# A change to a kernel

A Trainium2 kernel in raw Bass. Each change is traced through the code before it is run; then its result is given, and at the end why.

## The inputs

From the reference program:

~~~python
kernel_name = 'mk_seq_postln_d2_jaxref_r4_e9c903'
~~~

The reference program's inputs, by name, type and shape:

~~~text
L0_attn_x: float32 [8, 512, 256]
L0_attn_Wqkv: float32 [256, 768]
L0_attn_Wproj: float32 [256, 256]
L0_attn_bproj: float32 [256]
L0_attn_alpha: float32 [16]
L0_attn_beta: float32 [16]
L0_attn_gamma: float32 [16]
L0_attn_A: float32 [4, 32, 32]
L0_attn_Wphi1: float32 [4, 32, 16]
L0_attn_bphi1: float32 [4, 16]
L0_attn_Wphi2: float32 [4, 16, 4]
L0_attn_bphi2: float32 [4, 4]
L0_attn_Wpsi1: float32 [4, 32, 32]
L0_attn_bpsi1: float32 [4, 32]
L0_attn_ln_g: float32 [4, 32]
L0_attn_ln_b: float32 [4, 32]
L0_attn_Wpsi2: float32 [4, 32, 4]
L0_attn_bpsi2: float32 [4, 4]
L0_attn_mixing: float32 [4]
L0_attn_temp_scale: float32 []
L0_ffn_slot_query: float32 [1, 16, 256]
L0_ffn_d_Wq: float32 [256, 256]
L0_ffn_d_Wk: float32 [256, 256]
L0_ffn_d_Wv: float32 [256, 256]
L0_ffn_d_Wo: float32 [256, 256]
L0_ffn_d_bq: float32 [256]
L0_ffn_d_bk: float32 [256]
L0_ffn_d_bv: float32 [256]
L0_ffn_d_bo: float32 [256]
L0_ffn_c_Wq: float32 [256, 256]
L0_ffn_c_Wk: float32 [256, 256]
L0_ffn_c_Wv: float32 [256, 256]
L0_ffn_c_Wo: float32 [256, 256]
L0_ffn_c_bq: float32 [256]
L0_ffn_c_bk: float32 [256]
L0_ffn_c_bv: float32 [256]
L0_ffn_c_bo: float32 [256]
L0_ffn_e_ln_g: float32 [16, 256]
L0_ffn_e_ln_b: float32 [16, 256]
L0_ffn_e_W1: float32 [16, 256, 1024]
L0_ffn_e_b1: float32 [16, 1024]
L0_ffn_e_Wg: float32 [16, 256, 1024]
L0_ffn_e_bg: float32 [16, 1024]
L0_ffn_e_W2: float32 [16, 1024, 256]
L0_ffn_e_b2: float32 [16, 256]
L1_attn_Wq: float32 [256, 256]
L1_attn_Wk: float32 [256, 256]
L1_attn_Wv: float32 [256, 256]
L1_attn_Wo: float32 [256, 256]
L1_attn_gn_weight: float32 [256]
L1_attn_gn_bias: float32 [256]
L1_ffn_wqkv: float32 [2, 256, 1536]
L1_ffn_q_scale: float32 [2, 64]
L1_ffn_k_scale: float32 [2, 64]
L1_ffn_wo: float32 [2, 512, 256]
L1_ffn_ln_g: float32 [2, 256]
L1_ffn_ln_b: float32 [2, 256]
L1_ffn_w1: float32 [2, 256, 1364]
L1_ffn_b1: float32 [2, 1364]
L1_ffn_w2: float32 [2, 682, 256]
L1_ffn_b2: float32 [2, 256]
~~~

## The kernel

This version passes the check below. Parts that the changes do not touch are left out, as marked.

~~~python
import concourse.bass as bass
from concourse import mybir
from contextlib import ExitStack
F32 = mybir.dt.float32
BF16 = mybir.dt.bfloat16
ACT = mybir.ActivationFunctionType
ALU = mybir.AluOpType
AX = mybir.AxisListType
P = 128
SEQS, TOKENS, CH = 8, 512, 256
TILES = TOKENS // P
CHUNKS = CH // P
EPS = 1e-5
def split(ap, *sizes):
    names = "abcd"[:len(sizes)]
    return ap.rearrange(f"p ({' '.join(names)}) -> p {' '.join(names)}", **dict(zip(names, sizes)))
# ... lines 17 to 20 left out
def repeated(ap, count):
    return ap.unsqueeze(1).to_broadcast([ap.shape[0], count] + list(ap.shape[1:]))
# ... lines 23 to 25 left out
    def wait_ge(self, sem, value):
        if isinstance(sem, str):
            value += self.continues.get(sem, ("", 0))[1] if value else 0
            sem = self.s[sem]
        if value > self.seen.get(id(sem), 0):
            self.seen[id(sem)] = value
            self.e.wait_ge(sem, value)
# ... lines 33 to 38 left out
class Ring:
    def __init__(self, banks, uses, counts):
        self.banks, self.place, self.uses, self.counts = banks, {u: n for n, u in enumerate(uses)}, uses, counts
    def bank(self, use):
        return self.banks[self.place[use] % len(self.banks)]
    def emptied(self, use):
        n = self.place[use] - len(self.banks)
        if n < 0:
            return None
        kind, unit, index = self.uses[n]
        name, per, first, step = self.counts[kind]
# ... lines 50 to 52 left out
        self.arena, self.at, self.end = arena, at, end
# ... lines 54 to 62 left out
def tasks1():
# ... lines 64 to 69 left out
    for k in range(SEQS):
        if k + 1 < SEQS:
# ... lines 72 to 74 left out
            if k:
                for t, step in enumerate(((4 * k + 1, 0), (4 * k + 1, 2), (4 * k + 1, 3), (4 * k + 3, 1))):
                    at[step].append(("v", k + 1, t))
        if k:
# ... lines 79 to 83 left out
            for t, step in enumerate(((4 * k + 2, 3), (4 * k + 3, 0), (4 * k + 3, 2), (4 * k + 3, 3))):
# ... lines 85 to 90 left out
    for n, step in enumerate(((3, 0), (3, 2), (3, 3))):
# ... lines 92 to 96 left out
MISC = ("qk", "v", "shift", "gate", "slot", "proj", "turn0", "turn1")
def shift_at(u, t):
    return 0 <= u + 1 < UNITS and t == (1 if u >= 0 else 0)
class Block1:
    SEMS = ["a_made_p", "a_setup", "a_max", "a_exp", "a_av", "a_shift", "a_qk", "a_v", "a_proj", "a_put0", "a_put1", "a_gate", "a_e", "a_whole", "a_vr",
            "a_rows", "a_xTa", "a_m", "a_prep", "a_out", "a_scale", "a_x", "a_xTd", "a_cutv", "a_cutp", "a_gated", "a_inv", "a_stat", "a_rstd", "a_norm", "a_bias",
            "a_dve", "a_pool", "a_st0", "a_st1", "a_fetch0", "a_fetch1", "a_fetch2", "a_fetch3", "a_shl0", "a_shl1", "a_shl2", "a_shl3", "a_sho0", "a_sho1",
            "a_den_s", "a_den_l", "a_inv_s", "a_inv_l"]
    def layout1(self):
        nc, r = self.nc, Columns(self.arena, self.R, self.END)
        self.w1qkv = split(r.take(1536), CHUNKS, 3, CH)
        self.whole = [r.take(2 * TOKENS) for _ in range(2)]
# ... lines 109 to 117 left out
        assert r.at >= self.R + 11296 + PLACE2 * EARLY2
# ... lines 119 to 139 left out
        self.stacks_dram = nc.dram_tensor("stacks", (2 * SEQS, 2, STACK, HALF * TOKENS), BF16).ap()
        self.shift_dram = nc.dram_tensor("shifts", (UNITS, ROWS * UNIT, TOKENS), BF16).ap()
        self.dens_dram = nc.dram_tensor("dens", (SEQS, 2, UNIT, 4 * TOKENS), F32).ap()
        self.at1 = tasks1()
        uses = []
        for u in range(-LAG, UNITS):
            for t in range(TILES):
                if shift_at(u, t):
                    uses.append(("shift", u + 1, 0))
                uses += [x for x in self.at1[u, t] if x[0] in MISC]
        uses += [x for x in TAIL if x[0] in MISC]
        self.misc = Ring([7, 6], uses, {
            "qk": ("a_whole", 2, 1, 1), "v": ("a_vr", 4, 1, 1), "shift": ("a_rows", 1, 1, 1), "gate": ("a_gated", 0, 1, 1), "slot": ("slot", 0, 0, 1),
# ... lines 153 to 158 left out
    def bank1(self, use):
        return self.psum[:, (self.misc_early if use in self.misc_early.place else self.misc).bank(use)]
    def exp_bank1(self, k):
        late = (UNITS - LAG) * TILES * UNIT
        return 3 + k % 2 if k < late else (3, 4, 0, 1, 2)[(k - late) % 5]
    def tensor1(self, e, w):
        s = self.s
        for task in EARLY1:
            self.tensor1_task(e, w, *task)
        before = None
        for u, t in self.steps1():
            for j in range(UNIT):
                n = u + LAG
                if n < UNITS:
                    k = (n * TILES + t) * UNIT + j
                    stack = split(self.stack[n % 4].bitcast(BF16), 2, UNIT, TOKENS)
                    w.wait_ge("a_fetch%d" % (n % 4), 32 * (n // 4 + 1))
                    if k >= 3:
                        w.wait_ge("a_m", k - 2)
                    e.matmul(self.psum[:, k % 3], stack[0:STACK, 0, j, t * P:(t + 1) * P], stack[0:STACK, 1, j, :],
                             start=True, stop=True).then_inc(s["a_max"], 1)
                if u >= 0:
                    k = (u * TILES + t) * UNIT + j
                    stack = split(self.stack[u % 4].bitcast(BF16), 2, UNIT, TOKENS)
                    w.wait_ge("a_shl%d" % (u % 4), 16 * (u // 4 + 1))
                    late = k - (UNITS - LAG) * TILES * UNIT
                    if late >= 5:
                        w.wait_ge("a_e", k - 4)
                    elif late >= 2:
                        w.wait_ge("a_m", 4 * TILES * UNITS)
                    elif k >= 2:
                        w.wait_ge("a_e", k - 1)
                    e.matmul(self.psum[:, self.exp_bank1(k)], stack[:, 1, j, t * P:(t + 1) * P], stack[:, 0, j, :],
# ... lines 192 to 199 stand in the diff
        self.tensor1_values(e, w, *before)
        for kind, unit, index in TAIL:
            if kind == "s":
                self.tensor2_slot(e, w, unit)
            elif kind == "take":
                self.tensor2_take(e, w, unit - 2)
            else:
                self.tensor1_task(e, w, kind, unit, index)
    def tensor1_values(self, e, w, u, t):
        s, b, g, k = self.s, u // 4, u % 4, u * TILES + t
        ex, v, bank = self.ex[k % 3], self.values[b % 2], self.psum[:, 5]
        w.wait_ge("a_e", 4 * k + 4)
        w.wait_ge("a_vr", max(4 * b + 4, 8))
        if u == 0:
            w.wait_ge("a_gated", 2)
        elif t == 0:
            w.wait_ge("a_out", u)
        for j in range(UNIT):
            at = 32 * (4 * g + j) + (0 if g % 2 else 16)
            i = e.matmul(bank[32 * j:32 * j + 32, :], v[:, t, at:at + 32], ex[:, j], start=t == 0, stop=t == TILES - 1, skip_group_check=True)
        i.then_inc(s["a_av"], 1)
    def tensor1_task(self, e, w, kind, unit, index):
        s = self.s
        if kind == "gate0":
            self.tensor1_gate0(e, w)
        if kind not in MISC:
            return
        use = (kind, unit, index)
        bank = self.bank1(use)
        if use in self.misc_early.place:
            emptied = self.misc_early.emptied(use)
        else:
            emptied = self.misc.emptied(use) or ("a_vr", 8)
# ... lines 233 to 251 left out
        elif kind == "shift":
# ... lines 253 to 265 left out
        elif kind == "turn0" or kind == "turn1":
            c = 1 if kind == "turn1" else 0
            w.wait_ge("a_norm", unit + 1)
            for t in range(TILES):
                i = e.transpose(bank[:, t * P:(t + 1) * P], self.x_nat[:, unit, t, c * P:(c + 1) * P], self.ident)
# ... lines 271 to 297 left out
        s, S = self.s, self.S
# ... lines 299 to 321 left out
    def scalar1(self, e, w):
# ... lines 323 to 325 left out
        for u, t in self.steps1():
# ... lines 327 to 334 left out
            if shift_at(u, t):
# ... lines 336 to 339 left out
                e.activation(self.rows16[n % 2][0:ROWS * UNIT], self.bank1(("shift", n, 0))[0:ROWS * UNIT], ACT.Copy).then_inc(s["a_rows"], 1)
            for task in self.at1[u, t]:
                self.scalar1_task(e, w, *task)
        for kind, unit, index in TAIL:
# ... lines 344 to 348 left out
        s, S, bank = self.s, self.S, self.bank1((kind, unit, index)) if kind in MISC else None
# ... lines 350 to 397 left out
        s, S = self.s, self.S
# ... lines 399 to 408 left out
        before = None
# ... lines 410 to 424 left out
        for kind, unit, index in TAIL:
# ... lines 426 to 431 left out
    def vector1_setup(self, e, w):
        s, S, own = self.s, self.S, self.own1
# ... lines 434 to 445 left out
        for g in range(4):
            for n in range(3):
                e.tensor_copy(self.shift16[g][:, :, 2 + n], repeated(beta[:, n, 4 * g:4 * g + 4], TILES)).then_inc(own.up(), 1)
# ... lines 449 to 454 left out
    def vector1_shift(self, e, w, n):
# ... lines 456 to 459 left out
        e.tensor_tensor(mx, mx, repeated(self.S("a_beta")[:, 4 * g:4 * g + 4], TILES), ALU.subtract).then_inc(own.up(), 1)
# ... lines 461 to 468 left out
    def vector1_task(self, e, w, kind, unit, index):
# ... lines 470 to 485 left out
        elif kind == "proj":
            x = self.x_nat[:, unit, index]
# ... lines 488 to 498 left out
        elif kind == "apply":
            w.wait_ge("a_rstd", unit + 1)
            self.normalise(e, self.norm1[unit % 2], self.x_nat[:, unit], s["a_norm"])
# ... lines 502 to 506 left out
        elif kind == "slot" and index == 0:
# ... lines 508 to 512 left out
            for f in range(CHUNKS):
                i = e.tensor_tensor(self.q_blk[:, f], repeated(self.q_T[:, f], 16), spread(head_of[:, f], [P, 16, 16]), ALU.mult)
# ... lines 515 to 520 left out
        whole, left, part = self.whole[n % 2][:, 0:TOKENS], self.whole[n % 2][:, TOKENS:], self.parts[n % 2]
# ... lines 522 to 532 left out
        s, S, own, gated = self.s, self.S, self.own1, self.s["a_gated"]
# ... lines 534 to 587 left out
    def gpsimd1_task(self, e, w, kind, unit, index):
# ... lines 589 to 591 left out
        elif kind == "bias":
# ... lines 593 to 595 left out
            e.tensor_tensor(self.x_nat[:, unit], self.x_nat[:, unit], repeated(self.S("a_bproj"), TILES), ALU.add).then_inc(s["a_bias"], 1)
# ... lines 597 to 616 left out
    def sync1(self, e, w):
# ... lines 618 to 621 left out
        e.dma_start(self.wqk, split(self.dram["a_wqk"], CHUNKS, H1, 2 * HD1)).then_inc(s["l_wqk"], 16)
# ... lines 623 to 626 left out
        e.dma_start(self.pieces["small"], self.dram["small"]).then_inc(s["l_small"], 16)
        self.fetch1(e, w, 2)
        self.fetch1(e, w, 3)
        for u, t in self.steps1():
            if t == 0 and u >= 1 and u + 3 < UNITS:
                self.fetch1(e, w, u + 3)
            if shift_at(u, t):
# ... lines 634 to 644 left out
            if t == 2 and u == 0:
                for k, name in enumerate(("d_Wq", "d_WkT")):
                    e.dma_start(self.slot_w[k], split(self.dram[name], CHUNKS, CH)).then_inc(s["l_slot"], 16)
            if t == 2 and u == 2:
                e.dma_start(self.w1proj, split(self.dram["a_wproj"], 2, CH)).then_inc(s["l_wproj"], 16)
            for task in self.at1[u, t]:
                self.sync1_task(e, w, *task)
    def load1(self, e, kind, *sequences):
        xT = split(self.dram["xT"], SEQS, CHUNKS, TOKENS)
        for b in sequences:
            if kind == "x":
                e.dma_start(self.xT[:, b, :, 1:], xT[:, b]).then_inc(self.s["x%d" % b], 16)
            else:
                e.dma_start(self.x_nat[:, b], self.dram["x"][b].rearrange("(t p) c -> p t c", p=P)).then_inc(self.s["n%d" % b], 16)
    def fetch1(self, e, w, u):
        s, (half, g2) = self.s, divmod(u, 2)
        w.wait_ge("a_st0", 48 * (half + 1))
        w.wait_ge("a_st1", 48 * (half + 1))
        if u >= 4:
            w.wait_ge("a_exp", 16 * (u - 3))
        for side in range(2):
            e.dma_start(split(self.stack[u % 4].bitcast(BF16), 2, UNIT * TOKENS)[0:STACK, side],
                        self.stacks_dram[half, side, :, g2 * UNIT * TOKENS:(g2 + 1) * UNIT * TOKENS]).then_inc(s["a_fetch%d" % (u % 4)], 16)
    def sync1_task(self, e, w, kind, unit, index):
        s = self.s
        if kind != "qk":
            return
        n = 2 * unit + index
        if n < 4:
            w.wait_ge("a_cutv", n + 1)
        else:
            w.wait_ge("a_cutp", n - 3)
        part = self.parts[n % 2]
        to = self.stacks_dram[unit, index].rearrange("(n d) (h t) -> n (d h) t", d=HD1, h=HALF)
        if index == 0:
            runs = ((0, part[:, 0:3]), (3, part[:, 0:2]), (5, part[:, 0:1]))
        else:
            runs = ((0, repeated(part[:, 0], 3)), (3, repeated(part[:, 1], 2)), (5, part[:, 2:3]))
        for at, src in runs:
            e.dma_start(to[at:at + src.shape[1]].rearrange("n q t -> q n t"), src).then_inc(s["a_st%d" % index], 16)
# ... lines 685 to 690 stand in the diff
        ("take", 6, 0), ("s", 7, 0), ("s", 8, 0), ("s", 9, 0)]
FIRST_QUERIES, EXPERT_QUERIES = 3, 14
class Block2:
# ... lines 694 to 700 stand in the diff
        r = Columns(self.arena, self.R, self.R + 11296)
        self.work2 = [r.take(2 * TOKENS + 16) for _ in range(2)]
        self.aT2 = [split(r.take(TILES * 2 * P), TILES, 2, P) for _ in range(2)]
        gathered = r.at
        self.gathered = r.take(CHUNKS * H2 * P)
        wide = r.at
        wv, self.wo_d = r.take(512), [split(r.take(512), 2, CH)]
        self.wv_d = self.arena[:, wide:wide + 512 + HD1]
        self.W2 = {n: split(r.take(512), CHUNKS, CH) for n in ("c_Wq", "c_Wk", "c_Wv", "c_Wo")}
        self.W2["d_Wv"] = split(wv, CHUNKS, CH)
        self.ring2_at = r.at
        r = Columns(self.arena, self.R, gathered)
        self.padded = r.take(CHUNKS * EXPERTS * 32)
        self.first_query = split(r.take(1024), CHUNKS, TOKENS)
        slots = r.take(256 * 4 + 32)
        self.o2, self.h2, self.tmp2 = (slots[:, n * 256:(n + 1) * 256] for n in range(3))
        self.headsT = split(slots[:, 256:768], 4, P)
        self.oT, self.st2 = split(slots[:, 768:1024], CHUNKS, P), slots[:, 1024:]
        self.kvT = split(r.take(512), 2, CHUNKS, P)
        self.chosen = split(r.take(512), EXPERTS, 32)
        r = Columns(self.arena, gathered, wide)
        self.e_bias = [r.take(HIDDEN) for _ in range(2)]
        self.u2, self.g2 = r.take(HIDDEN), r.take(HIDDEN)
        r = Columns(self.arena, gathered, wide)
        self.vblk = [split(r.take(256), CHUNKS, P) for _ in range(SEQS)]
        self.hid2 = Columns(self.arena, wide, wide + HIDDEN).take(HIDDEN)
        r = Columns(self.arena, self.ring2_at, self.ring2_at + RING2 * PLACE2)
        self.ring2 = [r.take(PLACE2) for _ in range(RING2)]
        r = Columns(self.arena, self.R + 22336, r.at)
        assert r.end + 512 <= self.END - 512
        self.wo_d.append(split(self.arena[:, r.end:r.end + 512], 2, CH))
        self.kblk = split(r.take(512), CHUNKS, SEQS, 32)
        self.vo = [split(r.take(512), CHUNKS, CH) for _ in range(3)]
# ... lines 734 to 739 stand in the diff
        s, ps, a, b, c = self.s, self.psum, n, n - 1, n - 2
        if n == 0:
            w.wait_ge("a_m", 512)
            w.wait_ge("s_met", 1)
            w.wait_ge("s_con", 1)
            w.wait_ge("a_e", 4 * TILES * UNITS)
        for t in range(2):
            if a < SEQS:
                w.wait_ge("a_xTa", a + 1)
                w.wait_ge("a_xTd", a + 1)
                if a:
                    w.wait_ge("s_add", 2 * (a - 1) + t + 1)
                for k in range(CHUNKS):
                    i = e.matmul(ps[:, t], self.meet[:, k, t * P:(t + 1) * P], self.xT[:, a, k, 1:], start=k == 0, stop=k == 1)
                i.then_inc(s["s_sc"], 1)
            if 0 <= b < SEQS:
                w.wait_ge("s_norm", 2 * b + t + 1)
                if b:
                    w.wait_ge("s_aT", 2 * (b - 1) + t + 1)
                else:
                    w.wait_ge("a_e", 512)
                for k in range(TILES):
                    i = e.transpose(ps[:, 2 + t, k * P:(k + 1) * P], split(self.work2[b % 2][:, 0:1024], 2, TOKENS)[:, t, k * P:(k + 1) * P], self.ident)
                i.then_inc(s["s_turn"], 1)
        if c >= 0 and ("take", n, 0) not in TAIL:
            self.tensor2_take(e, w, c)
    def tensor2_take(self, e, w, c):
        s, ps = self.s, self.psum
        w.wait_ge("s_aT", 2 * c + 2)
        w.wait_ge("a_out", 32)
        if c >= 2:
            w.wait_ge("s_gath", c - 1)
        for k in range(CHUNKS):
            for t in range(TILES):
                i = e.matmul(ps[:, 4 + c % 2, k * 256:(k + 1) * 256], self.x_nat[:, c, t, k * P:(k + 1) * P], self.aT2[c % 2][:, t].rearrange("p t s -> p (t s)"),
                             start=t == 0, stop=t == TILES - 1)
        i.then_inc(s["s_take"], 1)
# ... lines 777 to 786 left out
    def tensor2(self, e, w):
# ... lines 788 to 818 left out
        for q in range(4):
            for which in range(2):
                for n in range(2):
# ... lines 822 to 831 left out
                    i.then_inc(s["x_up"], 1)
# ... lines 833 to 843 left out
            for n in range(2):
# ... lines 845 to 850 left out
                i.then_inc(s["x_down"], 1)
# ... lines 852 to 855 left out
            i.then_inc(s["x_down"], 1)
        w.wait_ge("x_out", 4)
        w.wait_ge("q_x", EXPERT_QUERIES)
        for n, name in enumerate(("c_Wk", "c_Wv")):
# ... lines 860 to 863 left out
        for n in range(SEQS + 4):
# ... lines 865 to 878 left out
                for t in range(TILES):
                    for f in range(CHUNKS):
                        for r in range(4):
                            rows, at = slice(32 * r, 32 * r + 32), 32 * (2 * t + f)
                            i = e.matmul(ps[:, r, at:at + 32], self.query(a)[rows, f, t * P:(t + 1) * P], self.kblk[rows, f, a], start=True, stop=True)
                i.then_inc(s["c_sc"], 1)
                bank = self.bank2(w, "vo", a)
                w.wait_ge("c_vb", a + 1)
                for f in range(CHUNKS):
                    i = e.matmul(bank[:, f * 256:(f + 1) * 256], self.vblk[a][:, f], W["c_Wo"][:, f], start=True, stop=True)
                i.then_inc(s["c_vo"], 1)
                if a < 2:
                    w.wait_ge("k_kv", 2)
                    self.tensor2_queries(e, w, (EXPERT_QUERIES + a,))
            if 0 <= c < SEQS:
                w.wait_ge("c_aT", 2 * c + 2)
                w.wait_ge("c_cp", c + 1)
                for pair in range(2):
                    if c:
                        w.wait_ge("c_x", 2 * (c - 1) + pair + 1)
                    else:
                        w.wait_ge("q_x", len(QUERIES))
                    for t in range(2):
                        for f in range(CHUNKS):
                            i = e.matmul(ps[:, 6 + pair, t * 256:(t + 1) * 256], self.p2[c % 2][:, 2 * pair + t, f], self.vo[c % 3][:, f], start=f == 0, stop=f == 1)
                    i.then_inc(s["c_av"], 1)
            if 0 <= d < SEQS:
                w.wait_ge("c_norm", d + 1)
                for k in range(CHUNKS):
                    bank = self.bank2(w, "turn%d" % k, d)
                    for t in range(TILES):
                        i = e.transpose(bank[:, t * P:(t + 1) * P], self.x_nat[:, d, t, k * P:(k + 1) * P], self.ident)
                    i.then_inc(s["c_put%d" % k], 1)
# ... lines 912 to 919 stand in the diff
    def bank2(self, w, kind, unit):
        uses = self.uses2
        place = uses.index((kind, unit))
        if place >= 2:
            kind, unit = uses[place - 2]
            w.wait_ge(*{"vo": ("c_cp", unit + 1), "pT0": ("c_aT", 2 * unit + 1), "pT1": ("c_aT", 2 * unit + 2), "turn0": ("c_xT0", unit + 1), "turn1": ("c_xT1", unit + 1)}[kind])
        return self.psum[:, 4 + place % 2]
    @property
    def uses2(self):
        uses = []
        for n in range(SEQS + 4):
            uses += [("pT0", n - 2), ("pT1", n - 2)] * (0 <= n - 2 < SEQS) + [("vo", n)] * (n < SEQS) + [("turn0", n - 4), ("turn1", n - 4)] * (0 <= n - 4)
        return uses
    def scalar2_slot(self, e, w, n):
        s, ps, a, b = self.s, self.psum, n, n - 1
        for t in range(2):
            if a < SEQS:
                work = split(self.work2[a % 2][:, 0:1024], 2, TOKENS)
                st = self.work2[a % 2][:, 1024:]
                w.wait_ge("s_neg", 2 * a + t + 1)
                e.activation(work[:, t], work[:, t], ACT.Exp, bias=st[:, t:t + 1], accum_out=st[:, 4 + t:5 + t]).then_inc(s["s_exp"], 1)
            if 0 <= b < SEQS:
                w.wait_ge("s_turn", 2 * b + t + 1)
                if b >= 2:
                    w.wait_ge("s_take", b - 1)
                e.activation(self.aT2[b % 2][:, :, t], split(ps[:, 2 + t], TILES, P), ACT.Copy).then_inc(s["s_aT"], 1)
    def scalar2_queries(self, e, w, units):
        for unit in units:
            b, f = QUERIES[unit]
            w.wait_ge("q_mm", unit + 1)
            e.activation(self.query(b)[:, f], self.psum[:, 7], ACT.Identity, bias=self.S("c_bq")[:, f:f + 1]).then_inc(self.s["q_x"], 1)
    def scalar2(self, e, w):
        s, ps = self.s, self.psum
        self.scalar2_queries(e, w, range(FIRST_QUERIES))
        hidT = split(self.hid2, 8, P)
        for q in range(4):
            for which, out in enumerate((self.u2, self.g2)):
                if q:
                    w.wait_ge("x_turn", 2 * q)
                for n in range(2):
                    w.wait_ge("x_up", 4 * q + 2 * which + n + 1)
                    e.activation(out[:, n * 512:(n + 1) * 512], ps[:, 2 * which + n], ACT.Silu).then_inc(s["x_act"], 1)
                self.scalar2_queries(e, w, self.queries_in(q, which))
            for n in range(2):
                w.wait_ge("x_turn", 2 * q + n + 1)
                if q:
                    w.wait_ge("x_down", 3 * q)
# ... lines 967 to 970 left out
        for n in range(SEQS + 4):
# ... lines 972 to 983 left out
            if 0 <= f < SEQS:
                w.wait_ge("c_rstd", f + 1)
                small, x = self.norm2[f % 2], self.x_nat[:, f]
# ... lines 987 to 1022 left out
    def vector2_take(self, e, w, n):
        s, ps, a, c = self.s, self.psum, n, n - 2
        if c >= 0:
            g_view = split(self.gathered, CHUNKS, H2, SEQS, SLOTS2)
            w.wait_ge("s_take", c + 1)
# ... lines 1028 to 1039 left out
    def vector2(self, e, w):
        s, S, ps, own = self.s, self.S, self.psum, self.own1
# ... lines 1042 to 1066 left out
        for c in range(CHUNKS):
            bias = repeated(split(S("e_b2T"), CHUNKS, SLOTS2)[:, c], SEQS)
# ... lines 1069 to 1071 left out
        for q in range(4):
# ... lines 1073 to 1076 left out
            w.wait_ge("x_down", 3 * q + 2)
            e.tensor_copy(tmp, ps[:, 6, 0:256]).then_inc(s["x_back"], 1)
            w.wait_ge("x_down", 3 * q + 3)
# ... lines 1080 to 1088 left out
        for f in range(CHUNKS):
            kb = split(self.kvT[:, 0, f], SEQS, SLOTS2).unsqueeze(2).to_broadcast([P, SEQS, 2, SLOTS2])
            i = e.tensor_tensor(split(self.kblk[:, f].rearrange("p b c -> p (b c)"), SEQS, 2, SLOTS2), kb, spread(repeated(S("pair_of"), SEQS), [P, SEQS, 2, SLOTS2]), ALU.mult)
# ... lines 1092 to 1094 left out
        for n in range(SEQS + 2):
# ... lines 1096 to 1098 left out
                w.wait_ge("c_exp", b + 1)
                e.tensor_reduce(den, split(x, 64, SLOTS2), AX.X, ALU.add).then_inc(own.up(), 1)
                w.wait_ge(own.sem, own.n)
                e.reciprocal(rden, den).then_inc(s["c_rden"], 1)
            if a < SEQS:
                x, mx = self.s2[a % 3][:, 0:1024], self.s2[a % 3][:, 1024:1088]
                scores = ps[:, 0:4, 0:256].rearrange("p r (g s) -> p r g s", s=SLOTS2)
                w.wait_ge("c_sc", a + 1)
                e.tensor_reduce(split(mx, 4, 16), scores, AX.X, ALU.max).then_inc(own.up(), 1)
                w.wait_ge(own.sem, own.n)
                if a >= 3:
                    w.wait_ge("c_turn", 2 * (a - 2))
                e.tensor_tensor(x.rearrange("p (g r s) -> p r g s", r=4, s=SLOTS2), scores, spread(split(mx, 4, 16), [P, 4, 16, SLOTS2]), ALU.subtract).then_inc(s["c_sub"], 1)
            if 0 <= c < SEQS:
                for pair in range(2):
                    y = self.x_nat[:, c, 2 * pair:2 * pair + 2]
                    w.wait_ge("c_av", 2 * c + pair + 1)
                    w.wait_ge("s_bias", c + 1)
                    e.tensor_tensor(y, y, split(ps[:, 6 + pair], 2, 256), ALU.add).then_inc(s["c_x"], 1)
                if c >= 2:
                    w.wait_ge("c_norm", c - 1)
                self.stats_of(e, w, "c_x", [2 * c + 1, 2 * c + 1, 2 * c + 2, 2 * c + 2], self.norm2[c % 2], self.x_nat[:, c], s["c_stat"])
        self.vector3_slot(e, w, 0)
    def vector2_kv(self, e, n, bias, scale):
        for f in range(CHUNKS):
            i = e.tensor_scalar(self.kvT[:, n, f], self.psum[:, 6 + n, f * P:(f + 1) * P], self.S(bias)[:, f:f + 1], scale, ALU.add, ALU.mult)
        i.then_inc(self.s["k_kv"], 1)
    def gpsimd2(self, e, w):
        s, st, own = self.s, self.st2, self.ownp1
        w.wait_ge("s_take", SEQS)
        e.memset(self.padded, 0.0).then_inc(s["h_zero"], 1)
        w.wait_ge("h_p", 1)
        e.tensor_scalar(st[:, 9:10], st[:, 7:8], EPS, None, ALU.add).then_inc(s["h_p"], 1)
        w.wait_ge("h_p", 2)
# ... lines 1133 to 1146 stand in the diff
                mv = split(small[:, 24:32], TILES, 2)
                w.wait_ge("c_stat", c + 1)
                e.tensor_scalar(small[:, 40:44], mv[:, :, 0], -1.0, None, ALU.mult).then_inc(own.up(), 1)
                self.rsqrt(e, w, small, own.sem)
                own.up()
                w.wait_ge(own.sem, own.n)
                e.tensor_tensor(small[:, 44:48], small[:, 40:44], small[:, 32:36], ALU.mult).then_inc(s["c_rstd"], 1)
    def gpsimd2_values(self, e, w, b):
        w.wait_ge("k_kv", 2)
        for f in range(CHUNKS):
            vb = split(self.kvT[:, 1, f], SEQS, SLOTS2)[:, b]
            i = e.tensor_tensor(split(self.vblk[b][:, f], 8, SLOTS2), repeated(vb, 8), spread(self.S("head_at"), [P, 8, SLOTS2]), ALU.mult)
        i.then_inc(self.s["c_vb"], 1)
    def sync2(self, e, w):
        s = self.s
        w.wait_ge("a_av", 4 * UNITS)
# ... lines 1163 to 1168 stand in the diff
        for n in ("c_Wq", "c_Wk", "c_Wv", "c_Wo"):
            e.dma_start(self.W2[n], split(self.dram[n], CHUNKS, CH)).then_inc(s["l_cw"], 16)
        for o in range(EARLY2):
            self.expert2(e, o)
        w.wait_ge("a_xTd", SEQS)
        w.wait_ge("a_xTa", SEQS)
# ... lines 1175 to 1193 stand in the diff
    SEMS = ["l_r", "l_decay"]
    CONTINUES = {
        "r_pq": ("a_qk", 32), "r_nat": ("a_v", 32), "r_kt": ("a_exp", 512), "r_st": ("a_shift", 32), "r_own": ("a_av", 128), "r_y": ("a_max", 512), "r_stat": ("a_gate", 9),
        "r_wo": ("a_proj", 32), "r_put0": ("a_put0", 16), "r_put1": ("a_put1", 16),
        "r_qk": ("a_m", 512), "r_mask": ("a_out", 32), "r_a": ("a_scale", 16), "r_sq": ("a_cutv", 4), "r_mean": ("a_inv", 8),
        "r_var": ("a_setup", 1), "r_yn": ("a_e", 512), "r_coef": ("s_con", 1), "r_x": ("a_x", 32), "r_sn": ("a_stat", 16), "r_norm": ("s_met", 1),
        "r_vn": ("a_vr", 32), "r_kn": ("q_x", 16), "r_xTa": ("a_xTa", 16), "r_xTb": ("a_whole", 40),
        "r_cum": ("a_cutp", 28), "r_rs": ("a_bias", 8), "r_rstd": ("a_rstd", 16)}
    def layout3(self):
        ring = Columns(self.arena, self.ring2_at, self.R + 22336)
        self.wq3, self.wkv3, self.wo3 = split(ring.take(512), CHUNKS, CH), split(ring.take(1024), CHUNKS, 2 * CH), split(ring.take(512), CHUNKS, CH)
        self.decay3 = [split(ring.take(1024), CHUNKS, TOKENS) for _ in range(2)]
        low = Columns(self.arena, self.R, self.R + 8224)
        self.a3 = [split(low.take(4 * TOKENS), 4, TOKENS) for _ in range(2)]
        self.qk3 = [split(r.take(2048), 2, CHUNKS, TOKENS) for r in (low, ring)]
        nat = [r.take(2048) for r in (low, ring)]
        self.kn3, self.vn3 = ([split(n[:, at:at + 1024], TILES, CH) for n in nat] for at in (0, 1024))
        state = Columns(self.arena, self.R + 8224, self.R + 8224 + 768)
        self.state3 = [split(state.take(3 * P), 3, P) for _ in range(2)]
        self.yn3 = [split(ring.take(2 * TOKENS), 2, TOKENS) for _ in range(2)]
        self.st3 = split(ring.take(64), 2, 32)
        self.norm3 = [ring.take(64) for _ in range(2)]
        uses = []
        for n in range(SLOTS3):
            uses += [("q", n, 0), ("q", n, 1), ("k", n, 0), ("k", n, 1), ("nat", n, 0), ("nat", n, 1)] * (n < SEQS)
            uses += [("turn0", n - 3, 0), ("turn1", n - 3, 0)] * (0 <= n - 3 < SEQS - 3)
        self.ring3 = Ring([0, 1], uses, {
            "turn0": ("r_xTb", 1, 1, 1), "turn1": ("r_xTa", 1, 1, 1), "q": ("r_qk", 4, 1, 1), "k": ("r_qk", 4, 3, 1), "nat": ("r_vn", 2, 1, 1)})
    def tensor3(self, e, w):
        for n in range(1, SEQS):
            self.tensor3_slot(e, w, n)
        self.tensor3_last(e, w)
    def tensor3_last(self, e, w):
# ... lines 1227 to 1382 left out
    def tensor3_turn(self, e, w, b, c):
# ... lines 1384 to 1394 left out
        for t in range(TILES):
            i = e.transpose(bank[:, t * P:(t + 1) * P], self.x_nat[:, b, t, c * P:(c + 1) * P], self.ident)
# ... lines 1397 to 1407 left out
    def scalar3_norm(self, e, w, b):
        small, x = self.norm3[b % 2], self.x_nat[:, b]
# ... lines 1410 to 1459 left out
    def vector3_stats(self, e, w, b):
        self.stats_of(e, w, "r_x", [2 * b + 1, 2 * b + 1, 2 * b + 2, 2 * b + 2], self.norm3[b % 2], self.x_nat[:, b], self.s["r_sn"])
    def vector3_add(self, e, w, b, pair):
        x, bank = self.x_nat[:, b, 2 * pair:2 * pair + 2], 5 if b == SEQS - 1 else 4 + pair
# ... lines 1464 to 1498 left out
    def vector3_state(self, e, w, b, g):
# ... lines 1500 to 1502 left out
        e.tensor_tensor(self.state3[g], split(self.psum[:, 2 + g, 0:3 * P], 3, P), repeated(self.S("same_head32"), 3), ALU.mult).then_inc(self.s["r_mask"], 1)
    def vector3_own(self, e, w, b, g):
# ... lines 1505 to 1507 left out
        for j in range(4):
            e.tensor_tensor(split(self.a3[g][:, j], TILES, P), split(self.psum[:, 2 + j], TILES, P), repeated(self.S("causal"), TILES), ALU.mult).then_inc(self.s["r_a"], 1)
# ... lines 1510 to 1526 left out
        own, st, S = self.own1, self.st3, self.S
# ... lines 1528 to 1532 left out
        e.tensor_tensor(st[:, :, 15], st[:, :, 8], st[:, :, 14], ALU.mult).then_inc(own.up(), 1)
        w.wait_ge(own.sem, own.n)
        e.tensor_tensor(st[:, :, 16], S("r_gb"), st[:, :, 15], ALU.subtract).then_inc(self.s["r_coef"], 1)
    def gpsimd3(self, e, w):
        for n in range(1, SEQS + 1):
            b, d = n - 1, n - 3
            if d >= 0:
                self.gpsimd3_norm(e, w, d)
            self.gpsimd3_state(e, w, b, 0)
            self.gpsimd3_state(e, w, b, 1)
            if n == SEQS:
                self.gpsimd4_rotary(e, w, 0)
                self.gpsimd4_swap(e, w, 0)
                self.gpsimd4_tile(e, w, 0)
            self.gpsimd3_rsqrt(e, w, b)
    def gpsimd3_norm(self, e, w, b):
        own, small = self.ownp1, self.norm3[b % 2]
        w.wait_ge("r_sn", b + 1)
        e.tensor_scalar(small[:, 40:44], split(small[:, 24:32], TILES, 2)[:, :, 0], -1.0, None, ALU.mult).then_inc(own.up(), 1)
        self.rsqrt(e, w, small, own.sem)
        own.up()
        w.wait_ge(own.sem, own.n)
        e.tensor_tensor(small[:, 44:48], small[:, 40:44], small[:, 32:36], ALU.mult).then_inc(self.s["r_rstd"], 1)
    def gpsimd3_state(self, e, w, b, g):
        own, s3 = self.ownp1, self.state3[g]
        w.wait_ge("r_mask", 2 * b + g + 1)
        e.tensor_tensor(s3[:, 1], s3[:, 1], s3[:, 0], ALU.add).then_inc(own.up(), 1)
        w.wait_ge(own.sem, own.n)
        e.tensor_tensor(s3[:, 2], s3[:, 2], s3[:, 1], ALU.add).then_inc(self.s["r_cum"], 1)
    def gpsimd3_rsqrt(self, e, w, b):
        own, st = self.ownp1, self.st3
        w.wait_ge("r_var", b + 1)
        e.tensor_scalar(st[:, :, 13], st[:, :, 11], EPS, None, ALU.add).then_inc(own.up(), 1)
        w.wait_ge(own.sem, own.n)
# ... lines 1567 to 1573 stand in the diff
        for n, name in enumerate(("decay_q", "decay_k")):
            e.dma_start(self.decay3[n], split(d[name], CHUNKS, TOKENS)).then_inc(self.s["l_decay"], 16)
LAYERS, H4, HD4, HID_TILES = 2, 8, 64, 6
PAIRS = H4 // 2
LAYER = SEQS * TILES
TILES4, MLPS = LAYERS * LAYER, LAYERS * SEQS
MLP_FIRST, MLP_STEP = 7, 4
SLOTS4 = MLP_STEP * (MLPS - 1) + MLP_FIRST + 9
PARTS_MLP = [
    [[(4, "gate", 5)], [(4, "lin", 1)], [(4, "lin", 2)], [(0, "shift", 0), (4, "lin", 3)]],
    [[(5, "lin", 5)], [(5, "lin", 4), (1, "hT", 0)], [(1, "hT", 1), (5, "down", 0)], [(5, "down", 1)]],
    [[], [(6, "down", 2), (6, "down", 3)], [(2, "gate", 0)], [(2, "gate", 1)]],
    [[(3, "gate", 2)], [(3, "lin", 0), (7, "back", 0)], [(7, "back", 1), (3, "gate", 3)], [(3, "gate", 4)]]]
PARTS_LAST = {(1, 2): [("shift", 0)]}
LIN_AT = (0, 1, 2, 3, 5, 4)
def mlp_pieces(slot, part):
    found = []
    for since, kind, index in PARTS_MLP[(slot - MLP_FIRST) % MLP_STEP][part - 1]:
        m = (slot - MLP_FIRST - since) // MLP_STEP
        if m == MLPS - 1 and kind in ("shift", "hT"):
            continue
        if 0 <= m < (SEQS if kind == "back" else MLPS):
            found.append((m, kind, index))
    last = slot - MLP_STEP * (MLPS - 1) - MLP_FIRST
    if (last, part) == (2, 2):
        found[1:1] = [(MLPS - 1, "hT", 0), (MLPS - 1, "hT", 1)]
    return found + [(MLPS - 1, kind, index) for kind, index in PARTS_LAST.get((last, part), ())]
def down_use(m, index):
    return ("down", m, index if m == MLPS - 1 else index // 2 * 2)
class Block4:
    SEMS = ["m_shifted", "l_wqk4", "l_wv4", "l_wo4", "l_w1", "l_w2", "l_rot", "t_qa", "t_rn", "m_hTa", "m_gelu", "m_half", "m_hp", "m_gate", "m_lin", "m_w2", "t_o"]
    CONTINUES = {
        "t_qk": ("x_up", 16), "t_v": ("x_turn", 8), "t_turn": ("s_turn", 16), "t_sc": ("s_sc", 16), "t_pT": ("c_turn", 16), "t_av": ("c_av", 16), "t_wo": ("q_mm", 16),
        "m_back0": ("s_take", 8), "m_back1": ("c_sc", 8),
# ... lines 1608 to 1610 left out
        "t_rden": ("a_xTd", 8), "t_pTd": ("s_add", 16), "t_x": ("a_x", 48), "t_norm": ("s_norm", 16), "m_stat": ("a_stat", 24), "m_norm": ("a_norm", 8),
        "m_hTd": ("s_neg", 16), "m_hid": ("k_kv", 2), "m_xw": ("s_gath", 8), "m_yTd": ("x_out", 4), "f_add": ("a_m", 544), "f_stat": ("a_prep", 32),
        "f_norm": ("a_out", 48), "m_rstd": ("a_rstd", 24), "m_bias": ("c_mul", 8), "f_rstd": ("s_bias", 8), "t_rotary": ("a_cutp", 44), "t_swap": ("a_gated", 15)}
    def layout4(self):
# ... lines 1615 to 1633 left out
        self.kept_dram = self.nc.dram_tensor("kept_x", (SEQS, P, TILES * CH), F32).ap()
        uses = []
        for n in range(SLOTS4):
            b, c = n - 1, n - 2
            for part in (1, 2, 3, 4):
                if part == 1 and 0 <= b < TILES4:
                    uses += [("q", b, 0), ("k", b, 0)]
                uses += [(kind, m, index) for m, kind, index in mlp_pieces(n, part) if kind != "shift" and (kind != "down" or (kind, m, index) == down_use(m, index))]
# ... lines 1642 to 1652 left out
        kind, m, index = self.ring4.uses[place]
# ... lines 1654 to 1823 left out
    def tensor4_mlp(self, e, w, slot, part):
        s = self.s
        for m, kind, index in mlp_pieces(slot, part):
            l, b = divmod(m, SEQS)
            if kind == "shift":
# ... lines 1829 to 1843 left out
            if kind == "back":
                w.wait_ge("m_xw", 2 * m + 2)
                for t in range(TILES):
                    i = e.transpose(bank[:, t * P:(t + 1) * P], self.x_nat[:, b, t, index * P:(index + 1) * P], self.ident)
# ... lines 1848 to 1940 left out
        to, bank = self.pT[i % 2][couple][:, :, 1], split(self.bank4("w", i, 2 * couple + 1)[:, 0:384], 2, 192)
# ... lines 1942 to 1946 left out
    def scalar4_mlp(self, e, w, slot, part):
        s, S = self.s, self.S
        for m, kind, index in mlp_pieces(slot, part):
            l, b = divmod(m, SEQS)
            if kind == "down" or kind == "shift":
# ... lines 1952 to 1965 left out
    def vector4(self, e, w):
        for n in range(1, SLOTS4):
# ... lines 1968 to 1995 left out
            if d is not None:
                x = self.x_nat[:, d // TILES % SEQS, d % TILES]
# ... lines 1998 to 2051 left out
    def vector4_rotate(self, e, w, i, side):
# ... lines 2053 to 2059 left out
        e.tensor_tensor(a1[:, side], b3, repeated(cos[:, t, side], H4), ALU.mult)
        for half in range(2):
            lo, hi = slice(32 * half, 32 * half + 32), slice(32 - 32 * half, 64 - 32 * half)
            k = e.tensor_tensor(a2[:, side, :, lo], b3[:, :, hi], repeated(sin[:, t, side, lo], H4), ALU.mult)
# ... lines 2064 to 2071 left out
        to, bank = self.pT[i % 2][couple][:, :, 0], split(self.bank4("w", i, 2 * couple)[:, 0:384], 2, 192)
# ... lines 2073 to 2077 left out
    def vector4_mlp(self, e, w, slot, part):
        s, S, own = self.s, self.S, self.own1
# ... lines 2080 to 2082 left out
        if part == 1:
            for m in range(SEQS, MLPS - 1):
                if slot == MLP_STEP * m + MLP_FIRST + 7:
                    w.wait_ge("f_rstd", m - SEQS + 1)
                    self.normalise(e, self.norm4[1], self.x_nat[:, m - SEQS], s["f_norm"])
        for m, kind, index in mlp_pieces(slot, part):
# ... lines 2089 to 2092 left out
            if kind == "down":
                if index % 2:
                    pair = index // 2
                    x = self.x_nat[:, b, 2 * pair:2 * pair + 2]
# ... lines 2097 to 2100 left out
            if kind == "shift":
# ... lines 2102 to 2117 left out
        for m in range(MLPS - 1):
# ... lines 2119 to 2121 left out
            elif part == 4 and b >= 0 and slot == MLP_STEP * m + MLP_FIRST + 6:
                x = self.x_nat[:, b]
# ... lines 2124 to 2130 left out
    def vector4_finish(self, e, w, m, t):
        s, own, small = self.s, self.own1, self.norm4[1]
        x = self.x_nat[:, m % SEQS]
# ... lines 2134 to 2184 left out
    def gpsimd4_rotary(self, e, w, l):
        rot = self.rot[l]
        w.wait_ge("l_rot", 16 * (l + 1))
        for at, scales in ((0, rot[:, 1024:1152]), (512, rot[:, 1152:1280])):
            table = split(rot[:, at:at + 512], TILES, 2 * HD4)
            e.tensor_tensor(table, table, repeated(scales, TILES), ALU.mult).then_inc(self.s["t_rotary"], 1)
    def gpsimd4_mlp(self, e, w, slot):
        s = self.s
        for m in range(MLPS):
            l, b = divmod(m, SEQS)
            r = slot - MLP_STEP * m - MLP_FIRST
            x = self.x_nat[:, b]
# ... lines 2197 to 2204 left out
            elif r == 1:
# ... lines 2206 to 2209 left out
                e.tensor_tensor(x, x, repeated(self.S(f"b_2{l}"), TILES), ALU.add).then_inc(s["m_bias"], 1)
# ... lines 2211 to 2223 left out
    def sync4(self, e, w):
        s, d = self.s, self.dram
# ... lines 2226 to 2234 left out
        for b in range(SEQS):
            w.wait_ge("r_norm", b + 1)
            e.dma_start(self.kept_dram[b], self.x_nat[:, b].rearrange("p t c -> p (t c)")).then_inc(s["x%d" % b], 16)
# ... lines 2238 to 2263 left out
        for t in range(TILES):
            w.wait_ge("f_norm", SEQS + t)
            e.dma_start(self.out[SEQS - 1].rearrange("(t p) c -> p t c", p=P)[:, t], self.x_nat[:, SEQS - 1, t]).then_inc(s["x%d" % (SEQS - 1)], 16)
        for b in range(SEQS):
            w.wait_ge("x%d" % b, 48 + 16 * TILES if b == SEQS - 1 else 64)
    def shift4(self, e, w, m):
        x, h, done = self.x_nat[:, m % SEQS, :, P:], split(self.hn, TILES, CH)[:, :, P:], self.s["m_shifted"]
# ... lines 2271 to 2275 left out
    def store4(self, e, w, b):
        w.wait_ge("f_norm", b + 1)
        e.dma_start(self.out[b].rearrange("(t p) c -> p t c", p=P), self.x_nat[:, b]).then_inc(self.s["x%d" % b], 16)
class Program(Block1, Block2, Block3, Block4):
    SEMS = ["l_keep", "l_small", "l_late", "l_wq", "l_wk", "l_wv", "l_wproj", "l_wqk", "edge"] + [n % b for n in ("x%d", "n%d") for b in range(SEQS)]
    COLUMNS = 206 * 256 + 448
    def __init__(self, nc, dram, small_at, out):
        self.nc, self.dram, self.small_at, self.out = nc, dram, small_at, out
    def build(self):
# ... lines 2285 to 2288 left out
        with ExitStack() as ctx:
            self.s = {n: ctx.enter_context(nc.semaphore(n)) for names in (Program.SEMS, *(block.SEMS for block in blocks)) for n in names}
            self.s.update({n: self.s[earlier] for n, (earlier, _) in continues.items()})
            self.arena = ctx.enter_context(nc.sbuf_tensor("arena", [P, self.COLUMNS], F32))
# ... lines 2293 to 2301 left out
    def layout(self):
        r = Columns(self.arena, 0, self.COLUMNS)
        self.x_nat = split(r.take(SEQS * TILES * CH), SEQS, TILES, CH)
        self.xT = split(r.take(SEQS * CHUNKS * (TOKENS + 1)), SEQS, CHUNKS, TOKENS + 1)
        self.pieces = {"keep": r.take(self.dram["keep"].shape[-1])}
        self.half, self.const, self.ident16 = r.take(48), r.take(16)[:, 0:2], r.take(64).bitcast(BF16)
        self.small_from = r.at
        self.pieces["small"] = r.take(self.dram["small"].shape[-1])
        self.pieces["late"] = r.take(self.dram["late"].shape[-1])
# ... lines 2311 to 2316 left out
    def S(self, name):
        group, at, n = self.small_at[name]
        return self.pieces[group][:, at:at + n]
# ... lines 2320 to 2343 left out
    def sync(self, e, w):
        s, d = self.s, self.dram
# ... lines 2346 to 2405 left out
    half = np.arange(0, 64, 2, dtype=f4)
# ... lines 2407 to 2422 left out
def _layouts(inp):
    import numpy as np
    I = {k: np.asarray(v) for k, v in inp.items()}
# ... lines 2426 to 2471 left out
    for n in ("d_bo", "c_bo"):
# ... lines 2473 to 2520 left out
def kernel(**inputs):
# ... lines 2522 to 2525 left out
    dram = {n: nc.dram_tensor(f"in_{n}", a.shape, mybir.dt.float32, kind="ExternalInput").ap() for n, a in arrays.items()}
    out = nc.dram_tensor("out_x", (8, 512, 256), mybir.dt.float32, kind="ExternalOutput").ap()
    Program(nc, dram, small_at, out).build()
    r = run_bass_kernel_spmd(nc, [{f"in_{n}": a for n, a in arrays.items()}], core_ids=[0])
    return r.results[0]["out_x"]
~~~

## The check

Each version is built for the chip and then run in the instruction-level simulator with its race detector on. The run must end, and the outputs must be finite and agree with the reference within bounds. A version can fail by a data race, a semaphore race, a deadlock, NaN or inf, wrong values, a read of memory that it has not written, or a refusal by the build. The simulator fills memory that was never written with NaN and refuses most reads of bytes that still belong to an earlier tile. The race detector takes semaphore waits and drains, with what follows from them, as order. Queue order serves between TensorE's matmuls and transposes, except in the row-tile case below; on another engine it does not order a compute instruction's write after an earlier compute instruction's read, whatever the distance. It also counts as data races, when nothing orders them, two engines on one PSUM bank and 32-partition quadrant, reads included; two matmuls from different row tiles of one tiling mode into one bank and quadrant; and two Pool instructions in which different Q7 cores both read or both write the same 16 partitions, the cores being counted from each operand's start partition. A wait on an engine's compute instruction covers its earlier compute instructions. Most reads of SBUF or PSUM bytes last written under another tensor's name are refused, padding included.

## Change 1, to the kernel above

~~~diff
--- before.py
+++ after.py
@@ -192,8 +192,10 @@
                              start=True, stop=True).then_inc(s["a_exp"], 1)
                 if j == 1 and before is not None:
                     self.tensor1_values(e, w, *before)
+                    if shift_at(u, t):
+                        self.tensor1_task(e, w, "shift", u + 1, 0)
             before = (u, t) if u >= 0 else None
-            if shift_at(u, t):
+            if shift_at(u, t) and u < 0:
                 self.tensor1_task(e, w, "shift", u + 1, 0)
             for task in self.at1[u, t]:
                 self.tensor1_task(e, w, *task)
@@ -685,6 +687,9 @@
 H2, SLOTS2, EXPERTS, HIDDEN = 16, 16, 16, 1024
 RING2, EARLY2, PLACE2 = 5, 3, 4096
 ORDER2 = [(m, 2 * q + n) for q in range(4) for m in ("e_W1", "e_Wg", "e_W2") for n in range(2)]
+EXTRA2 = (RING2, RING2 + 1)
+def ring_use2(o):
+    return o if o < RING2 else o - len(EXTRA2)
 QUERIES = [(b, f) for b in range(SEQS) for f in range(CHUNKS)]
 TAIL = [("gather", 7, 0), ("apply", 6, 0), ("s", 0, 0), ("turn0", 6, 0), ("turn1", 6, 0), ("inverse", 7, 0), ("s", 1, 0), ("s", 2, 0), ("scale", 7, 0), ("scale", 7, 1),
         ("s", 3, 0), ("proj", 7, 0), ("proj", 7, 1), ("s", 4, 0), ("proj", 7, 2), ("proj", 7, 3), ("norm", 7, 0), ("s", 5, 0), ("apply", 7, 0), ("s", 6, 0), ("turn0", 7, 0), ("turn1", 7, 0),
@@ -694,7 +699,7 @@
     SEMS = ["l_slot", "l_dw", "l_cw", "l_eb", "s_mm", "s_blk", "s_met", "s_con", "s_sc", "s_turn", "s_take", "s_add", "s_neg", "s_norm", "s_gath", "s_exp", "s_aT", "s_bias",
             "h_mm", "h_v", "h_p", "h_hT", "h_zero", "q_mm", "q_x", "x_up", "x_act", "x_turn", "x_hidT", "x_down", "x_back", "x_mul", "x_out",
             "k_mm", "k_kv", "c_kb", "c_vb", "c_vo", "c_cp", "c_sc", "c_sub", "c_exp", "c_rden", "c_mul", "c_turn", "c_aT", "c_av", "c_x"]
-    SEMS += ["l_e%d" % n for n in range(RING2)]
+    SEMS += ["l_e%d" % n for n in range(RING2)] + ["l_away", "l_extra0", "l_extra1"]
     CONTINUES = {"c_stat": ("a_stat", 8), "c_rstd": ("a_rstd", 8), "c_norm": ("a_rows", 32), "c_put0": ("a_put0", 8), "c_put1": ("a_put1", 8),
                  "c_xT0": ("a_whole", 32), "c_xT1": ("a_xTa", 8)}
     def layout2(self):
@@ -734,6 +739,8 @@
         self.s2 = [r.take(1024 + 192) for _ in range(3)]
         self.p2 = [split(r.take(1024), TILES, CHUNKS, P) for _ in range(2)]
         self.norm2 = [r.take(64) for _ in range(2)]
+        self.extra2 = [self.x_nat[:, 4 * n:4 * n + 4].rearrange("p b t c -> p (b t c)") for n in range(2)]
+        self.away_dram = self.nc.dram_tensor("away_x", (SEQS, P, TILES * CH), F32).ap()
     def query(self, b):
         return self.xT[:, b - 1, :, 1:] if b else self.first_query
     def tensor2_slot(self, e, w, n):
@@ -912,8 +919,12 @@
             if n == SEQS + 1:
                 self.tensor3_slot(e, w, 0)
     def landed2(self, w, o):
-        w.wait_ge("l_e%d" % (o % RING2), 16 * (o // RING2 + 1))
-        return split(self.ring2[o % RING2], 4, PLACE2 // 4)
+        if o in EXTRA2:
+            w.wait_ge("l_extra%d" % EXTRA2.index(o), 16)
+            return split(self.extra2[EXTRA2.index(o)], 4, PLACE2 // 4)
+        use = ring_use2(o)
+        w.wait_ge("l_e%d" % (use % RING2), 16 * (use // RING2 + 1))
+        return split(self.ring2[use % RING2], 4, PLACE2 // 4)
     def queries_in(self, q, place):
         unit = FIRST_QUERIES + 4 * q + place
         return (unit,) if unit < EXPERT_QUERIES else ()
@@ -1133,14 +1144,14 @@
         e.tensor_tensor(st[:, 8:9], st[:, 9:10], self.half[:, 0:1], ALU.pow).then_inc(s["h_p"], 1)
         w.wait_ge("h_hT", 1)
         for b in range(SEQS):
-            e.tensor_tensor(self.x_nat[:, b], self.x_nat[:, b], repeated(self.S("c_bo"), TILES), ALU.add).then_inc(s["s_bias"], 1)
-        for b in range(SEQS):
             self.gpsimd2_values(e, w, b)
         for n in range(SEQS + 2):
             if n < SEQS:
                 x = split(self.s2[n % 3][:, 0:1024], 64, SLOTS2)
                 w.wait_ge("c_rden", n + 1)
                 e.tensor_tensor(x, x, spread(self.s2[n % 3][:, 1152:1216], [P, 64, SLOTS2]), ALU.mult).then_inc(s["c_mul"], 1)
+                w.wait_ge("n%d" % n, 32)
+                e.tensor_tensor(self.x_nat[:, n], self.x_nat[:, n], repeated(self.S("c_bo"), TILES), ALU.add).then_inc(s["s_bias"], 1)
             if n >= 1 and n - 1 < SEQS:
                 c = n - 1
                 small = self.norm2[c % 2]
@@ -1163,6 +1174,8 @@
         w.wait_ge("a_inv_l", 64 * SEQS)
         w.wait_ge("a_st0", 48 * 16)
         w.wait_ge("a_st1", 48 * 16)
+        for b in range(SEQS - 1):
+            self.away2(e, w, b)
         wo = split(self.dram["d_Wo"], 4, CH)
         e.dma_start(self.W2["d_Wv"], split(self.dram["d_Wv"], CHUNKS, CH)).then_inc(s["l_dw"], 16)
         e.dma_start(self.wo_d[0], wo[:, 0:2]).then_inc(s["l_dw"], 16)
@@ -1175,19 +1188,32 @@
         e.dma_start(self.wo_d[1], wo[:, 2:4]).then_inc(s["l_dw"], 16)
         for o in range(EARLY2, RING2):
             self.expert2(e, o)
+        self.away2(e, w, SEQS - 1)
+        w.wait_ge("l_away", 16 * SEQS)
+        for n, o in enumerate(EXTRA2):
+            w.wait_ge("s_take", 4 * n + 4)
+            m, x = ORDER2[o]
+            e.dma_start(self.extra2[n], self.dram[m][x]).then_inc(s["l_extra%d" % n], 16)
         w.wait_ge("h_mm", 1)
         for n, name in enumerate(("e_b1", "e_bg")):
             e.dma_start(self.e_bias[n][0:EXPERTS], self.dram[name]).then_inc(s["l_eb"], 16)
-        for o in range(len(ORDER2) - RING2):
-            q, half = o // 6, o % 6
+        for o in range(RING2 + len(EXTRA2), len(ORDER2)):
+            earlier = next(k for k in range(o) if k not in EXTRA2 and ring_use2(k) == ring_use2(o) - RING2)
+            q, half = earlier // 6, earlier % 6
             if half < 4:
                 w.wait_ge("x_up", 4 * q + half + 1)
             else:
                 w.wait_ge("x_down", 3 * q + half - 3)
-            self.expert2(e, o + RING2)
+            self.expert2(e, o)
+        for b in range(SEQS):
+            e.dma_start(self.x_nat[:, b].rearrange("p t c -> p (t c)"), self.away_dram[b]).then_inc(s["n%d" % b], 16)
+    def away2(self, e, w, b):
+        w.wait_ge("a_norm", b + 1)
+        e.dma_start(self.away_dram[b], self.x_nat[:, b].rearrange("p t c -> p (t c)")).then_inc(self.s["l_away"], 16)
     def expert2(self, e, o):
         m, x = ORDER2[o]
-        e.dma_start(self.ring2[o % RING2], self.dram[m][x]).then_inc(self.s["l_e%d" % (o % RING2)], 16)
+        use = ring_use2(o)
+        e.dma_start(self.ring2[use % RING2], self.dram[m][x]).then_inc(self.s["l_e%d" % (use % RING2)], 16)
 H3, HD3 = 8, 32
 SLOTS3 = SEQS + 3
 class Block3:
@@ -1567,7 +1593,7 @@
         e.tensor_tensor(st[:, :, 12], st[:, :, 13], self.half[:, 0:2], ALU.pow).then_inc(self.s["r_rs"], 1)
     def sync3(self, e, w):
         d = self.dram
-        w.wait_ge("x_up", 16)
+        w.wait_ge("x_down", 10)
         e.dma_start(self.wq3, split(d["r_WqT"], CHUNKS, CH)).then_inc(self.s["l_r"], 16)
         e.dma_start(self.wkv3, split(d["r_WkvT"], CHUNKS, 2 * CH)).then_inc(self.s["l_r"], 16)
         e.dma_start(self.wo3, split(d["r_WoT"], CHUNKS, CH)).then_inc(self.s["l_r"], 16)
~~~

### Trace

1. The diff, in order.
- `tensor1`: the "shift" task moves to j == 1, after `tensor1_values`; for u < 0 it stays after the j loop.
- `EXTRA2 = (5, 6)` and `ring_use2` renumber expert loads over five 4096-column ring places.
- Three semaphores: `l_away`, `l_extra0`, `l_extra1`.
- `extra2` views `x_nat[0:4]` and `x_nat[4:8]` as two places; `away_dram` is new.
- `landed2` picks the place and the semaphore.
- `gpsimd2` moves the `c_bo` add into its main loop behind `n%d` >= 32.
- `sync2` stores `x_nat` away, loads the extras, reloads on a new schedule, and restores `x_nat`.
- `sync3` waits `x_down` 10 instead of `x_up` 16.

2. Which steps issue the shift? `shift_at` is true at (-1, 0) and at (u, 1) for u >= 0 with u + 1 < UNITS. At (-1, 0) `before` is None, and the retained branch issues it. At (0, 1) `before` is (0, 0), so the new branch issues it at j == 1; the middle trip (15, 1) has (15, 0) and the last one also has the preceding tile. Each shift is issued exactly once.

3. Does its ring place change? `uses` puts the shift before `at1[u, t]` tasks of the same step, and it still precedes them. It uses bank 7 or 6, while values use bank 5, the max matmuls use 0-2 and exp uses 3-4 until late. The alternation is intact.

4. Could the earlier shift deadlock? It now precedes the matmuls of j = 2, 3 in step (u, 1). If the vector queue prepared this shift only after the maxima of those matmuls, a cycle would exist. The vector loop and the shift's own waits are left out. Printed facts: unit u+1 has its maxima made at step u+1-LAG, so the shift's data need not come from the current step. The scalar copy only consumes the result. Nothing printed forms a cycle; this remains an open risk.

5. Stores away. `away2` waits `a_norm` b+1, the same count that the transposes of sequence b need, so the final block-1 value is present. `m_norm` continues `a_norm` from 8, so each sequence gives one increment. For b = 0..6 the wait reaches 7, met by ("apply", 6, 0), second in TAIL. Does that apply need a load behind the wait in `sync2`? The slot weights `d_Wq` and `d_WkT` come in `sync1`, and the apply belongs to block 1; none of the moved loads feeds it. b = 7 is stored after `a_xTd` and `a_xTa` waits of 8, hence after its norm.

6. Extras written over `x_nat`. Sync first waits `l_away` >= 16*8 = 128, the full sum of eight stores. A shared DMA semaphore is ambiguous at intermediate values, as the Trainium skill's DMA page says of in-flight sharing, but the full total leaves no missing increment. Then `s_take` >= 4 for places 0-3 and >= 8 for 4-7. `tensor2_take` is the last printed TensorE reader of each sequence; the transposes of sequences 0-3 are before TAIL, and ("turn1", 7, 0) precedes ("take", 6, 0), hence the eighth take. Both waits cover them. Writers before `a_norm` are covered by step 5.

7. Shape and legality. `x_nat[:, 0:4]` holds 4*4*256 = 4096 contiguous fp32 columns, equal to `PLACE2`, and `split(..., 4, 1024)` fits. The destination is SBUF, the source DRAM. The store is SBUF [P, 1024] to `away_dram[b]` [P, 1024]. The ring gives no new SBUF need.

8. Reload schedule. Uses are o for 0-4 and o-2 for 7-23, giving 22 uses. o = 7: use 5, target use 0, earlier = 0, wait `x_up` 1. o = 11: target 4, earlier = 4, wait `x_down` 1. o = 12: use 10, target 5; k = 5, 6 are skipped, earlier = 7, q 1, half 1, wait `x_up` 6. o = 23: use 21, target 16, earlier = 18, q 3, half 0, wait `x_up` 13. Each wait names the reader of the displaced use. `landed2(12)` waits `l_e0` for 16*3, and place 0 has had uses 0, 5, 10: consistent.

9. Can these waits cycle with the tensor queue? For o = 7 only the product of o = 0 is needed. At o = 12, the product of 7 is needed, and 7 was loaded five iterations before. At o = 23 the product of 18 is needed, loaded earlier. Each needed load precedes its wait, and extras 5 and 6 are issued before all of them. Their waits need slot work only, whose weights are already issued.

10. Restore. Are the extras finished? Load 5 is q 0, half 5, read by `x_down` 2; load 6 is q 1, half 0, read by `x_up` 5. Before the restore the loop has waited `x_up` 13 and, for earlier = 17, `x_down` 8. Both readers are covered. The away bytes were confirmed by `l_away` 128.

11. The `n%d` count. `load1` adds 16, the restore adds 16, so 32 means both have landed. Could an old wait for 16 be met by the new increment? The original load feeds the projection and residual work ahead of `a_norm`, and the restore follows that norm. No other printed increment of `n%d` exists; `store4` uses `x%d`.

12. The moved bias add. The removed loop stood behind `h_hT`, and that wait remains. The add now follows `n%d` 32, which transitively follows all takes. Vector waits `s_bias` c+1 before adding into `x_nat[:, c]`. Cycle check: Pool trip 0 needs `c_rden` 1, made by vector at n = 1; vector first needs `s_bias` 1 at n = 2. Middle: Pool trip 3 needs `c_rden` 4, from vector n = 4 ahead of its c = 2 part; `s_bias` 4 is needed at vector n = 5. Pool's trip 3 then waits `c_stat` 3, made at vector n = 4 from `s_bias` 3, already given. Trip 7 gives `s_bias` 8, matching `f_rstd` continuing from 8. No cycle. The restore needs only expert progress, before this stage.

13. `sync3`. `layout3` from `ring2_at` takes 512+1024+512+2048 = 4096 columns for the loads: exactly place 0. Its last use is 20, o = 22, q 3, half 4, read by `x_down` 10. The new threshold is exact. Place 1 last holds o = 23, read by `x_down` 11; the block-3 engine writes there come after tensor's `x_out` 4. `kblk`, `vo`, `s2` and `p2` lie in places 2-4, whose last uses 17, 18, 19 are older, and their writers come after the experts.

14. Semaphore number: 25 + 49 + 56 + 2 + 17 = 149, below the 256 on the core, of which some are reserved. Part of `CONTINUES` is left out; nothing printed continues from an `l_e` or `n%d` semaphore whose total changed.

15. Weighing. The riskiest new access is the expert weights landing on `x_nat`; `w.wait_ge("l_away", 16 * SEQS)` with the `s_take` waits closes its start, and the reload loop's waits close its end. The one unclosed point is the vector order around the moved shift, in lines left out. The printed lines give no fault, so the forecast is a pass.

Verdict before the run: it passes the check (chance of passing: 79 in 100).

### Result

The version passed the check. It also gave the right result on a Trainium2 chip.

## Why change 1 passed

A near version failed with a data race:

~~~text
RaceCondition: Single-core race (core 0)
WRITE(arena) without proper synchronization with prior op WRITE(arena) that updates l_e0 to 80, but this WRITE only waited on l_e0 >= 64. Both are SDMA packets (numbered per (queue, engine) ring, over the whole run, in the order their producers registered them): prior is packets on HWDGE queue of SP (qSPDynamicHW) engines 0,1,2,3,4,5,6,7,8,9,10,11,12,13,14,15 (#289 on engine 0); current is packets on HWDGE queue of SP (qSPDynamicHW) engines 0,1,2,3,4,5,6,7,8,9,10,11,12,13,14,15 (#299 on engine 0): same ring (engine 0), but no packet from #289 up to (not including) #299 carries DMB or WB, and a [cut]
[cut]
~~~

From that version to this one:

~~~diff
--- before.py
+++ after.py
@@ -1594,5 +1594,5 @@
     def sync3(self, e, w):
         d = self.dram
-        w.wait_ge("x_up", 16)
+        w.wait_ge("x_down", 10)
         e.dma_start(self.wq3, split(d["r_WqT"], CHUNKS, CH)).then_inc(self.s["l_r"], 16)
         e.dma_start(self.wkv3, split(d["r_WkvT"], CHUNKS, 2 * CH)).then_inc(self.s["l_r"], 16)
~~~

The place most likely to break is ring place 0, which `sync3` reuses. `ring_use2` numbers the loads 0 to 4 and then `o - 2`. Place 0 therefore carries o = 0, 7, 12, 17 and 22, and its fifth load brings `l_e0` to 80. Load 22 is q 3, half 4, whose reader is counted by `x_down` 3*3 + 4 - 3 = 10. `layout3` puts `wq3`, `wkv3`, `wo3` and both `decay3` buffers on exactly those 4096 columns.

The line that keeps this right is `w.wait_ge("x_down", 10)`. The near version kept `w.wait_ge("x_up", 16)`. That fitted the old numbering, where place 0 ended with o = 20, read by `x_up` 15. In the new numbering it vouches only for load 17, hence "only waited on l_e0 >= 64" against a prior write that "updates l_e0 to 80". The prior write is load 22; the current one is likely the `wq3` load, since the message names only packets.

The deciding rule is in the message and in the Trainium skill's page on DMA: on the same engine or queue, a later DMA's write is not ordered after an earlier DMA's write of the same bytes without a wait from which the first one's completion follows. On a chip the near version, not run there, could also overwrite weights before TensorE reads them.

The trace in hindsight. The forecast was right. Step 13 decided it: it found that the five block-3 loads fill place 0 and that its last load is o = 22, read by `x_down` 10. The near version's message confirms this, because `l_e0` 80 is the fifth load.

Recounts agree: 5 + 17 = 22 ring uses, `x_up` 6 for o = 12, `x_up` 13 for o = 23, `x_down` 8 before the restore, and 149 semaphores.

Step 4 rested on left-out vector lines, and the pass settles its doubt about a cycle around the moved shift. Step 2 assumed the order of `steps1`. Steps 8, 10 and 13 inferred the expert readers from the reload formula, since the `landed2` calls are left out.

To carry over. When a change renumbers the loads of a buffer ring, recompute which load is the last in each place and who reads it. Then check every later wait that hands that place to a new DMA, including waits in another phase's function.
